# A change to a kernel

A Trainium2 kernel in raw Bass. Each change is traced through the code before it is run; then its result is given, and at the end why.

## The inputs

From the reference program:

~~~python
kernel_name = 'mk_xattn_ffn_d2_seqx_r8_85df9a'
~~~

The reference program's inputs, by name, type and shape:

~~~text
x: float32 [8, 256, 256]
ctx_2048: float32 [8, 1601, 256]
mask_1xSxS2_ff0: float32 [1, 256, 1601]
mask_BxS2_bf1: bool [8, 1601]
L0_xattn_Wq: float32 [256, 2048]
L0_xattn_bq: float32 [2048]
L0_xattn_Wk: float32 [256, 512]
L0_xattn_bk: float32 [512]
L0_xattn_Wv: float32 [256, 512]
L0_xattn_bv: float32 [512]
L0_xattn_Wo: float32 [2048, 256]
L0_xattn_qn_w: float32 [128]
L0_xattn_kn_w: float32 [128]
L0_ffn_A: float32 [64, 16, 256]
L0_ffn_B: float32 [64, 256, 16]
L0_ffn_W: float32 [256, 256]
L0_ffn_bias: float32 [256]
L1_xattn_Wq: float32 [256, 256]
L1_xattn_Wk: float32 [256, 64]
L1_xattn_Wv: float32 [256, 64]
L1_xattn_Wo: float32 [256, 256]
L1_ffn_w_gate: float32 [8, 256]
L1_ffn_w1: float32 [8, 704, 256]
L1_ffn_w2: float32 [8, 256, 704]
L1_ffn_w3: float32 [8, 704, 256]
~~~

## The kernel

This version passes the check below. Parts that the changes do not touch are left out, as marked.

~~~python
from contextlib import ExitStack
import concourse.bass as bass
from concourse import mybir
ALU = mybir.AluOpType
ACT = mybir.ActivationFunctionType
AX = mybir.AxisListType
F32 = mybir.dt.float32
F32R = mybir.dt.float32r
P = 128
B, S, H = 8, 256, 256
KC = H // P
QT = S // P
# ... lines 13 to 27 left out
        self.at = [{s: i for i, s in enumerate(s for s in part if s[0] in kinds)} for part in lists]
# ... lines 29 to 38 left out
    def before(self, part, b, step=None):
        n = 0 if step is None else self.at[part][step]
        return n if part == 0 else len(self.at[0]) + b * len(self.at[1]) + n
def stand(eng, passed):
    eng.sem_inc(passed, 1)
# ... lines 44 to 53 left out
def first_plan():
    tiles, per = G0 * HPG0 * QT, HPG0 * QT
    slots = [[] for _ in range(tiles + 2)]
    for g in range(G0):
        nxt, to = divmod(g + 1, G0)
        at = g * per
# ... lines 60 to 71 left out
    for t in range(tiles + 2):
        pair = t // 2 - 1
# ... lines 74 to 99 left out
        if t % 2 == 0 and pair >= 0:
            steps += [("norm", pair, 0, 0)]
        steps += late
    return with_negated(steps)
def first_attention(nc, x, out, ctxT, mask, wq, wkv, wo, bias, qn, kn):
# ... lines 105 to 108 left out
    TILES, PAIRS = G0 * HPG0 * QT, G0 * HPG0
    assert wq.shape[0] == G0
    C = 1
    with ExitStack() as ctx:
# ... lines 113 to 128 left out
        q_hi, q_lo = ([sb(f"{n}{i}", [P, HPG0, S], F32R) for i in range(2)] for n in ("q_hi", "q_lo"))
        prob = [sb(f"prob{i}", [P, SKP]) for i in range(PROBS)]
        pt_hi, pt_lo = (sb(n, [P, KT, S], F32R) for n in ("pt_hi", "pt_lo"))
# ... lines 132 to 134 left out
        heads = sb("heads", [P, HPG0, S])
        x_in = sb("x_in", [P, QT, H])
        x_out = sb("x_out", [P, QT, H])
        xT = sb("xT", [P, KC, S])
        rows = sb("rows", [P, S])
        ident = sb("ident", [P, P])
# ... lines 141 to 145 left out
        inv = sb("inv", [P, 2, 2])
# ... lines 147 to 174 left out
        def batches(eng, body):
            body(0, -1, [s for s in steps if s[-1]])
            if B > 1:
                with eng.Fori(0, B - 1) as b:
# ... lines 179 to 184 left out
        def _(sp):
            sp.sem_inc(x_stored, C)
# ... lines 187 to 233 left out
        def _(pool):
            for s in (wkv_split, v_split):
                pool.sem_inc(s, C)
# ... lines 237 to 240 left out
            nc.gpsimd.memset(ident[:, :], 0.0).then_inc(const_set, 1)
            pool.wait_ge(const_set, 2)
            nc.gpsimd.affine_select(out=ident[:, :], in_=ident[:, :], compare_op=ALU.not_equal, fill=1.0, base=0,
                                    pattern=[[-1, P]], channel_multiplier=1).then_inc(const_ok, 1)
            pool.wait_ge(const_ok, 2 + PROBS)
            def batch(part, b, _):
                for g, nxt in groups(part):
# ... lines 248 to 269 left out
                    nc.gpsimd.tensor_tensor(q3, q3, qrstd[:, :].unsqueeze(2).to_broadcast([P, QT * HPG0, HD0]),
# ... lines 271 to 278 left out
                    nc.gpsimd.tensor_tensor(k3, k3, krstd[:, :].unsqueeze(2).to_broadcast([P, KT, HD0]),
# ... lines 280 to 285 left out
        def _(pe):
            for s in (bank_full, pv_done):
                pe.sem_inc(s, C)
# ... lines 289 to 294 left out
            def batch(part, b, order):
                for step in order:
# ... lines 297 to 300 left out
                    if kind == "xt":
                        pe.wait_ge(x_norm, nb * QT + QT)
                        for c in range(KC):
                            for q in range(QT):
                                mm = nc.tensor.transpose(ps[:, c * S + q * P:c * S + (q + 1) * P],
                                                         q_raw[:, q, c * P:(c + 1) * P], ident[:, :])
# ... lines 307 to 326 left out
                    elif kind == "kt":
                        pe.wait_ge(k_norm, nb * G0 + n + 1)
                        for i, k in enumerate(KGROUPS[j]):
                            mm = nc.tensor.transpose(ps[:, i * P:(i + 1) * P], kv_raw[:, k, 0:HD0], ident[:, :])
                        mm.then_inc(bank_full, 1)
                    elif kind == "qt":
                        pe.wait_ge(q_norm, nb * G0 + n + 1)
                        for i in range(HPG0):
                            mm = nc.tensor.transpose(ps[:, i * P:(i + 1) * P], q_raw[:, j, i * HD0:(i + 1) * HD0],
                                                     ident[:, :])
                        mm.then_inc(bank_full, 1)
                    elif kind == "scores":
                        g, at = divmod(n, HPG0 * QT)
                        head, q = divmod(at, QT)
                        if at == 0 and j == 0:
# ... lines 342 to 351 left out
                    elif kind == "turn":
                        pe.wait_ge(exp_ok, b * TILES + n + 1)
                        for i, k in enumerate(KGROUPS[j]):
                            mm = nc.tensor.transpose(ps[:, i * P:(i + 1) * P], prob[n % PROBS][:, k * P:(k + 1) * P],
                                                     ident[:, :])
                        mm.then_inc(bank_full, 1)
                    elif kind == "pv":
                        g = n // HPG0
                        if j == 0:
                            pe.wait_ge(taken, b * PAIRS + n + C)
# ... lines 362 to 364 left out
                        for k in KGROUPS[j]:
                            mm = split_mm(ps_o[:, 0:S], (v_hi[g % 2][:, k, :], v_lo[g % 2][:, k, :]),
                                          (pt_hi[:, k, :], pt_lo[:, k, :]), k == 0, k == KT - 1)
                        mm.then_inc(pv_done, 1)
                    elif kind == "row":
                        pe.wait_ge(inv_ok, b * PAIRS + n + 1)
                        for q in range(QT):
                            mm = nc.tensor.matmul(ps[:, q * P:(q + 1) * P],
                                                  inv[:, n % 2, q:q + 1].to_broadcast([P, P]), ident[:, :],
                                                  start=True, stop=True)
                        mm.then_inc(bank_full, 1)
                    elif kind == "wo":
                        pe.wait_ge(taken, b * PAIRS + (n + 1) * HPG0 + C)
                        pe.wait_ge(wo_in, (b * G0 + n) * 16 + 16)
                        for q in range(QT):
                            for i in range(HPG0):
                                mm = nc.tensor.matmul(ps[:, q * H:(q + 1) * H], heads[:, i, q * P:(q + 1) * P],
# ... lines 382 to 385 left out
        def _(act):
            def batch(part, b, order):
                for step in order:
# ... lines 389 to 396 left out
                    elif kind == "vh":
                        is_free(act, part, b, ("kv", n, 6, nxt), 1)
                        if part:
                            act.wait_ge(pv_done, nb * PAIRS * 4 + (n - 1) * HPG0 * 4 + C)
                        nc.scalar.copy(v_hi[n % 2][:, :, :], kv_raw[:, :, HD0:]).then_inc(v_high, 1)
                    elif kind in ("kt", "qt", "turn"):
# ... lines 403 to 418 left out
                        else:
                            pair, q = divmod(n, QT)
                            if q == 0:
                                act.wait_ge(pv_done, (b * PAIRS + pair - 1) * 4 + j + 1 + C if pair
                                            else b * PAIRS * 4 + C)
# ... lines 424 to 430 left out
                    elif kind == "row":
                        ps = is_full(act, part, b, step)
                        act.wait_ge(taken, b * PAIRS + n + C)
                        nc.scalar.copy(rows[:, :], ps[:, 0:S]).then_inc(bank_free[ring.bank(part, step)], 1)
            batches(act, batch)
        @block.vector
        def _(dve):
            for s in (*bank_free, k_sum, taken):
                dve.sem_inc(s, C)
            dve.sem_inc(scored, C + 1)
# ... lines 441 to 443 left out
            def batch(part, b, order):
                for step in order:
                    kind, n, j, nxt = step
                    nb = b + nxt
                    free = bank_free[ring.bank(part, step)] if step in ring.at[part] else None
# ... lines 449 to 471 left out
                    elif kind == "kv":
# ... lines 473 to 479 left out
                        nc.vector.tensor_tensor(kv_raw[:, 2 * j:2 * j + w, :],
                                                ps[:, 0:w * 2 * HD0].rearrange("p (k d) -> p k d", k=w),
                                                bias_g[:, HPG0 * HD0:].unsqueeze(1).to_broadcast([P, w, 2 * HD0]),
# ... lines 483 to 541 left out
                    elif kind == "rinv":
# ... lines 543 to 547 left out
                        nc.vector.reciprocal(inv[:, n % 2, :], total[:, 2 * n % 4:2 * n % 4 + 2]).then_inc(inv_ok, 1)
                    elif kind == "norm":
                        dve.wait_ge(pv_done, (b * PAIRS + n) * 4 + 4 + C)
# ... lines 551 to 556 left out
                        nc.vector.tensor_tensor(heads[:, n % HPG0, :], ps_o[:, 0:S], rows[:, :],
                                                ALU.mult).then_inc(taken, 1)
                    elif kind == "wo":
# ... lines 560 to 567 left out
                        if n == G0 - 1:
                            is_free(dve, part, b, step, 1)
                            dve.sem_inc(x_done, 1)
# ... lines 571 to 575 left out
def first_ffn(nc, x, out, wa, wb, ww, bias, spent):
    TILES = B * S // P
# ... lines 578 to 582 left out
    with ExitStack() as ctx:
# ... lines 584 to 592 left out
        ident, half = sb("ident", [P, P]), sb("half", [P, 1])
# ... lines 594 to 623 left out
        def turns(eng, body):
            body(-1, [o for o in ORDER if o[2]])
            with eng.Fori(0, TILES // PER - 1) as i:
# ... lines 627 to 630 left out
        def _(sp):
            sp.sem_inc(stored, C)
# ... lines 633 to 638 left out
            with sp.Fori(1, TILES // PER) as i:
# ... lines 640 to 649 left out
        def _(pool):
# ... lines 651 to 653 left out
            nc.gpsimd.memset(ident[:, :], 0.0).then_inc(const_set, 1)
# ... lines 655 to 664 left out
        def _(pe):
            pe.sem_inc(zt_full, 2 * CC)
            pe.sem_inc(xt_full, CC)
            pe.sem_inc(y_full, PER)
# ... lines 669 to 735 left out
        def _(dve):
            for s in (xt_low, y_read):
                dve.sem_inc(s, C)
            dve.sem_inc(v_used, CC)
            dve.sem_inc(zt_low, CC)
# ... lines 741 to 745 left out
            NORM_LINKS, PICK_LINKS = 2, 9
            def turn(i, order):
# ... lines 748 to 750 left out
                for kind, n, nxt in order:
# ... lines 752 to 767 left out
                    elif kind == "pick":
                        at = t * PICK_LINKS
# ... lines 770 to 813 left out
HD1, NH1, G1, HPG1 = 16, 16, 4, 4
PAD = -3.0e38
def second_plan():
# ... lines 817 to 824 left out
    for t in range(tiles + 2):
        g, at = divmod(t, per)
        work = turns(g + 1).get(at, []) if g < G1 else []
        if g == G1 // 2:
            work = work + {0: [("ln", 0, 0, 1), ("xt", 0, 0, 1)], 1: [("qp", 0, 0, 1)], 2: [("kv", 0, 0, 1)],
                           4: [("kv", 0, 1, 1)], 6: [("kv", 0, 2, 1)], 7: [("kv", 0, 3, 1)]}.get(at, [])
# ... lines 831 to 840 left out
        steps += [("rows", t - tiles, 0, 0)] if t >= tiles else []
# ... lines 842 to 847 left out
        if t == tiles - 1:
            steps.append(("inv", 0, 0, 0))
        steps += maxima.get(t, [])
    return with_negated(steps + [("wo", 0, 0, 0), ("wo", 1, 0, 0)])
def second_attention(nc, x, out, ctxT, mask, alibi, wq, wkv, wo):
    steps = second_plan()
    TURN_BANKS, PROBS = 3, 3
    ring = Ring(steps, ("xt", "kv", "qp", "kt", "qt", "turn", "rows", "wo"), TURN_BANKS)
    TILES = NH1 * QT
    ROWS = 4 * HD1
    C = 1
    with ExitStack() as ctx:
# ... lines 860 to 871 left out
        qq = [sb(f"qq{i}", [P, HPG1, S], F32R) for i in range(2)]
        vv = sb("vv", [P, KT, G1, 2, HD1], F32R)
# ... lines 874 to 877 left out
        pt_hi, pt_lo = ([sb(f"{n}{i}", [P, KT, S], F32R) for i in range(2)] for n in ("pt_hi", "pt_lo"))
        heads = sb("heads", [P, HPG1, S])
        x_in, x_res, x_out, xn = (sb(n, [P, QT, H]) for n in ("x_in", "x_res", "x_out", "xn"))
        xT = sb("xT", [P, KC, S])
        ident, half = sb("ident", [P, P]), sb("half", [P, QT])
        top, negmax = sb("top", [P, 4, 2]), sb("negmax", [P, 4])
        total, inv = sb("total", [P, QT * HPG1 * G1]), sb("inv", [P, QT * HPG1 * G1])
        inv_rows = sb("inv_rows", [P, QT * HPG1 * G1, P // G1])
# ... lines 886 to 910 left out
        def batches(eng, body):
            body(0, -1, [s for s in steps if s[-1]])
            if B > 1:
                with eng.Fori(0, B - 1) as b:
# ... lines 915 to 918 left out
        def _(sp):
            sp.sem_inc(x_stored, C)
# ... lines 921 to 941 left out
        def _(pool):
            for s in (x_kept, ctx_used, q_low, v_split, k_low):
                pool.sem_inc(s, C)
# ... lines 945 to 947 left out
            nc.gpsimd.memset(ident[:, :], 0.0).then_inc(const_set, 1)
# ... lines 949 to 954 left out
            nc.gpsimd.affine_select(out=ident[:, :], in_=ident[:, :], compare_op=ALU.not_equal, fill=1.0, base=0,
                                    pattern=[[-1, P]], channel_multiplier=1).then_inc(const_ok, 1)
            for t in k_rows:
                nc.gpsimd.tensor_scalar(t[:, :, ROWS:ROWS + 2], place[:, :].unsqueeze(2).to_broadcast([P, KT, 2]),
# ... lines 959 to 967 left out
            def keys(b, g):
# ... lines 969 to 974 left out
                pool.wait_ge(k_high, (b * G1 + g) * 2 + 2)
# ... lines 976 to 978 left out
            def batch(part, b, _):
# ... lines 980 to 1005 left out
                pool.sem_inc(ctx_used, 1)
# ... lines 1007 to 1014 left out
                for i in range(G1):
                    v = kv_raw[:, :, P // 2 + i * HD1:P // 2 + (i + 1) * HD1]
                    nc.gpsimd.tensor_scalar(vv[:, :, i, 0, :], v, 1.0, None, ALU.mult).then_inc(v_high, 1)
                pool.wait_ge(v_high, nb * G1 + G1)
                for i in range(G1):
# ... lines 1020 to 1024 left out
        def _(pe):
            for s in (bank_full, pv_done):
                pe.sem_inc(s, C)
            pe.wait_ge(const_ok, 8 + PROBS)
            pe.wait_ge(w_in, 48)
            def batch(part, b, order):
                for step in order:
                    kind, n, j, nxt = step
                    nb = b + nxt
                    if kind in ("xt", "qp", "kv", "kt", "qt", "turn", "rows", "wo"):
                        ps = is_free(pe, part, b, step, 0)
                    if kind == "xt":
                        pe.wait_ge(x_norm, nb * QT + QT)
                        for c in range(KC):
                            for q in range(QT):
                                mm = nc.tensor.transpose(ps[:, c * S + q * P:c * S + (q + 1) * P],
                                                         xn[:, q, c * P:(c + 1) * P], ident[:, :])
# ... lines 1042 to 1057 left out
                    elif kind == "kt":
                        pe.wait_ge(k_low, (nb * G1 + n) * 2 + 2 + C)
                        for i, k in enumerate(KGROUPS[j]):
                            mm = nc.tensor.transpose(ps[:, i * P:(i + 1) * P], k_rows[n % 2][:, k, :], ident[:, :])
                        mm.then_inc(bank_full, 1)
                    elif kind == "qt":
                        pe.wait_ge(q_low, (nb * QT + QT) * 2 + C)
                        for i in range(HPG1):
                            mm = nc.tensor.transpose(ps[:, i * P:(i + 1) * P], q_rows[:, j, n * HPG1 + i, :],
                                                     ident[:, :])
# ... lines 1068 to 1082 left out
                    elif kind == "turn":
                        pe.wait_ge(exp_ok, b * TILES + n + 1)
                        for i, k in enumerate(KGROUPS[j]):
                            mm = nc.tensor.transpose(ps[:, i * P:(i + 1) * P], prob[n % PROBS][:, k * P:(k + 1) * P],
                                                     ident[:, :])
                        mm.then_inc(bank_full, 1)
                    elif kind == "pv":
                        if j == 0:
                            pe.wait_ge(taken, b * NH1 + n + C)
                            if n == 0:
                                pe.wait_ge(v_split, (b + 1) * G1 + C)
                        is_free(pe, part, b, ("turn", 2 * n + 1, j, 0), 1)
                        for k in KGROUPS[j]:
                            v = vv[:, k, :, :, :].rearrange("p g c d -> p (g c d)")
                            nc.tensor.matmul(ps_o[:, 0:S], v, pt_hi[n % 2][:, k, :], start=k == 0, stop=False)
                            mm = nc.tensor.matmul(ps_o[:, 0:S], v, pt_lo[n % 2][:, k, :], start=False,
                                                  stop=k == KT - 1)
                        mm.then_inc(pv_done, 1)
                    elif kind == "rows":
                        pe.wait_ge(inv_step, b + 1)
                        for i in range(2):
                            for q in range(QT):
                                at = (q * HPG1 + 2 * n + i) * G1
                                mm = nc.tensor.matmul(ps[:, i * S + q * P:i * S + (q + 1) * P],
                                                      inv_rows[:, at:at + G1, :].rearrange("p g r -> p (g r)"),
                                                      ident[:, :], start=True, stop=True)
                        mm.then_inc(bank_full, 1)
                    elif kind == "wo":
                        if n == 0:
                            for s in (("rows", 0, 0, 0), ("rows", 1, 0, 0)):
                                is_free(pe, part, b, s, 1)
                        for i in range(HPG1):
                            mm = nc.tensor.matmul(ps[:, 0:H], heads[:, i, n * P:(n + 1) * P], wo_s[:, i, :],
# ... lines 1116 to 1119 left out
        def _(act):
            act.sem_inc(taken, C)
            def batch(part, b, order):
                for step in order:
                    kind, n, j, nxt = step
                    nb = b + nxt
                    if kind in ("xt", "qp", "kv"):
# ... lines 1127 to 1133 left out
                        else:
                            if j == 0:
                                act.wait_ge(k_low, nb * G1 * 2 + C)
                                act.wait_ge(v_split, nb * G1 + C)
# ... lines 1138 to 1160 left out
                    elif kind == "exp":
# ... lines 1162 to 1165 left out
                        at = (q * HPG1 + head % HPG1) * G1 + head // HPG1
                        nc.scalar.activation(prob[n % PROBS][:, 0:SKC], prob[n % PROBS][:, 0:SKC], ACT.Exp,
                                             bias=negmax[:, n % 4:n % 4 + 1], scale=1.0,
                                             accum_out=total[:, at:at + 1]).then_inc(exp_ok, 1)
                    elif kind == "take":
# ... lines 1171 to 1174 left out
                        own = slice(g * P // G1, (g + 1) * P // G1)
                        nc.scalar.copy(heads[own, i, :], ps_o[own, 0:S]).then_inc(taken, 1)
            batches(act, batch)
        @block.vector
        def _(dve):
            for s in (*bank_free, mask_ok, inv_ok, x_done):
                dve.sem_inc(s, C)
            dve.sem_inc(scored, C + 1)
            nc.vector.memset(maskt[:, SK:], PAD)
            def batch(part, b, order):
                for step in order:
# ... lines 1186 to 1237 left out
                    elif kind == "inv":
                        dve.wait_ge(exp_ok, (b + 1) * TILES)
                        nc.vector.reciprocal(inv[:, :], total[:, :]).then_inc(inv_ok, 1)
                        dve.wait_ge(inv_ok, b + 1 + C)
                        nc.vector.tensor_copy(inv_rows[:, :, :], inv[:, :].unsqueeze(2).to_broadcast(
                            [P, QT * HPG1 * G1, P // G1])).then_inc(inv_step, 1)
                    elif kind == "rows":
# ... lines 1245 to 1248 left out
                    elif kind == "wo":
# ... lines 1250 to 1255 left out
                        if n == 1:
                            is_free(dve, part, b, ("wo", 0, 0, 0), 1)
                            is_free(dve, part, b, ("wo", 1, 0, 0), 1)
                            dve.sem_inc(x_done, 1)
            batches(dve, batch)
NE, INNER, TOP2 = 8, 704, 2
IT = -(-INNER // P)
# ... lines 1263 to 1266 left out
TOKENS = B * S
ROWS1 = 2 * P
WORK = TOKENS * TOP2 // ROWS1 + NE - 1
assert WORK % 2
def second_ffn(nc, x, out, wg, w13, w2, table, xs, ys):
    TILES = TOKENS // P
    BLK = 4
# ... lines 1274 to 1276 left out
    PAIRS = WORK // 2
    C = 1
    with ExitStack() as ctx:
# ... lines 1280 to 1286 left out
        W13, W2 = 2 * KC * IT * P, IT * H
        w_raw = [sb(f"w_raw{i}", [P, W13 + W2]) for i in range(2)]
        w13_raw = [w[:, 0:W13].rearrange("p (g c i) -> p g c i", g=2, c=KC) for w in w_raw]
        w2_raw = [w[:, W13:].rearrange("p (m h) -> p m h", m=IT) for w in w_raw]
        xT = w_raw[1][:, 0:BLK * H].rearrange("p (n c s) -> p n c s", n=BLK, c=KC)
        w13_hi, w13_lo = ([sb(f"{n}{i}", [P, 2, KC, IT * P], F32R) for i in range(2)] for n in ("w13_hi", "w13_lo"))
        w2_hi, w2_lo = ([sb(f"{n}{i}", [P, IT, H], F32R) for i in range(2)] for n in ("w2_hi", "w2_lo"))
        rows_s = [sb(f"rows{i}", [P, 2, H]) for i in range(2)]
        rT_hi, rT_lo = ([sb(f"{n}{i}", [P, KC, ROWS1], F32R) for i in range(2)] for n in ("rT_hi", "rT_lo"))
        gate = sb("gate", [P, BANKS, ROWS1])
        h_raw = sb("h_raw", [P, IT, ROWS1])
        h_hi, h_lo = ([sb(f"{n}{i}", [P, IT, ROWS1], F32R) for i in range(2)] for n in ("h_hi", "h_lo"))
        y_s = [sb(f"y{i}", [P, 2, H]) for i in range(2)]
        ident, half, zero = sb("ident", [P, P]), sb("half", [P, BLK]), sb("zero", [P, H])
# ... lines 1301 to 1304 left out
        first, second, keep, upto, since, slot, part = (
            sb(n, [P, NE, TILES]) for n in ("first", "second", "keep", "upto", "since", "slot", "part"))
# ... lines 1307 to 1309 left out
        number = sb("number", [P, WORK])
        before = sb("before", [P, WORK, NE])
        expert_f = sb("expert_f", [P, WORK])
        expert = sb("expert", [P, WORK], mybir.dt.int32)
# ... lines 1314 to 1323 left out
        (c_in, const_set, const_ok, zeroed, ln_step, var_ok, rstd_ok, x_norm, xt_full, xt_ok, l_full, route_step,
         kept, slots_full, known, placed, spread_out, rt_full, rt_high, rt_low, w_high, w13_low, w2_low, h_full,
         gate_ok, h_ok, h_high, h_split, y_full, y_read, value_step, added, summed, stored, sp_passed) = (
            sem(n) for n in ("c_in", "const_set", "const_ok", "zeroed", "ln_step", "var_ok", "rstd_ok", "x_norm",
                             "xt_full", "xt_ok", "l_full", "route_step", "kept", "slots_full", "known", "placed",
                             "spread_out", "rt_full", "rt_high", "rt_low", "w_high", "w13_low", "w2_low", "h_full",
                             "gate_ok", "h_ok", "h_high", "h_split", "y_full", "y_read", "value_step", "added",
# ... lines 1331 to 1336 left out
        def own(m):
            return slice(0, P) if m < IT - 1 else slice(P - REST, P)
# ... lines 1339 to 1342 left out
        def spread(ap, n):
            return ap.unsqueeze(2).to_broadcast([P, ap.shape[1], n])
# ... lines 1345 to 1348 left out
        def _(sp):
            for s in y_out:
                sp.sem_inc(s, C)
# ... lines 1352 to 1358 left out
            sp.dma_start(xs.rearrange("(p n) h -> p n h", p=P),
                         zero[:, :].unsqueeze(1).to_broadcast([P, WORK * 2, H])).then_inc(zeroed, 16)
# ... lines 1361 to 1365 left out
                sp.dma_start(rows_s[i][:, :, :], xs_t[bass.ds(j, 1)].rearrange("o p q h -> (o p) q h")).then_inc(
                    r_in[i], 16)
            def store_rows(j, i):
                sp.wait_ge(y_read, 2 * j + 2 + 2)
# ... lines 1370 to 1376 stand in the diff
                stand(sp, sp_passed)
                load_weights(j + 2, i)
# ... lines 1379 to 1395 stand in the diff
                sp.wait_ge(summed, BLK * (blk + 1))
                t = slice(blk * BLK, (blk + 1) * BLK)
                sp.dma_start(out[t].rearrange("t p h -> p t h"), acc[:, t, :]).then_inc(stored, 16)
            sp.wait_ge(stored, 16 * BLOCKS)
        @block.gpsimd
        def _(pool):
            pool.sem_inc(h_split, IT)
            nc.gpsimd.memset(zero[:, :], 0.0).then_inc(const_ok, 1)
            nc.gpsimd.memset(half[:, :], -0.5).then_inc(const_ok, 1)
            nc.gpsimd.memset(ident[:, :], 0.0).then_inc(const_set, 1)
# ... lines 1406 to 1408 left out
            nc.gpsimd.memset(h_raw[:, IT - 1, :], 0.0).then_inc(const_ok, 1)
            nc.gpsimd.iota(order[:, :], pattern=[[-1, NE]], base=NE - 1, channel_multiplier=0,
                           allow_small_or_imprecise_dtypes=True).then_inc(const_ok, 1)
            nc.gpsimd.iota(number[:, :], pattern=[[1, WORK]], base=0, channel_multiplier=0,
                           allow_small_or_imprecise_dtypes=True).then_inc(const_ok, 1)
            pool.wait_ge(const_set, 3)
            nc.gpsimd.affine_select(out=ident[:, :], in_=ident[:, :], compare_op=ALU.not_equal, fill=1.0, base=0,
# ... lines 1416 to 1429 left out
            def split(j, i):
                pool.wait_ge(w_high, 3 * j + 3)
                nc.gpsimd.tensor_tensor(w2_lo[i][:, :, :], w2_raw[i], f(w2_hi[i][:, :, :]),
                                        ALU.subtract).then_inc(w2_low, 1)
            def low(j, i, m):
                pool.wait_ge(h_high, j * IT + m + 1)
                nc.gpsimd.tensor_tensor(h_lo[i][:, m, :], h_raw[:, m, :], f(h_hi[i][:, m, :]),
                                        ALU.subtract).then_inc(h_split, 1)
            split(0, 0)
            low(0, 0, 0)
            low(0, 0, 1)
# ... lines 1441 to 1449 stand in the diff
                low(WORK - 1, 0, m)
            pool.wait_ge(y_out[0], 16 * (PAIRS + 1) + C)
            pool.wait_ge(y_out[1], 16 * PAIRS + C)
# ... lines 1453 to 1458 left out
        def _(pe):
            pe.sem_inc(y_full, 3)
# ... lines 1461 to 1468 left out
            for t in range(TILES):
# ... lines 1470 to 1472 left out
                for c in range(KC):
                    mm = nc.tensor.transpose(ps_h[:, t % BLK, 0, c * P:(c + 1) * P], xn[:, t, c * P:(c + 1) * P],
                                             ident[:, :])
# ... lines 1476 to 1489 left out
            def rows(j, i, pair):
                pe.wait_ge(r_in[i], pair * 16 + 16)
                pe.wait_ge(rt_low, j + C)
                for c in range(KC):
                    for q in range(2):
                        mm = nc.tensor.transpose(ps_x[:, c, q * P:(q + 1) * P], rows_s[i][:, q, c * P:(c + 1) * P],
                                                 ident[:, :])
                mm.then_inc(rt_full, 1)
            def hidden(j, i, m):
# ... lines 1499 to 1501 left out
                pe.wait_ge(h_ok, j * IT + m + 1)
                w = slice(m * P, (m + 1) * P)
                for g in range(2 if m < IT - 1 else 1):
                    for c in range(KC):
                        mm = split_mm(ps_h[:, (i * IT + m) % BANKS, g, :], (w13_hi[i][:, g, c, w], w13_lo[i][:, g, c, w]),
                                      (rT_hi[i][:, c, :], rT_lo[i][:, c, :]), c == 0, c == KC - 1)
                mm.then_inc(h_full, 1)
            def outputs(j, i):
                pe.wait_ge(w2_low, j + 1)
                for q in range(2):
                    pe.wait_ge(y_read, 2 * j + q + 1)
                    for m in range(IT):
                        if q == 0:
                            pe.wait_ge(h_split, j * IT + m + 1 + IT)
                        k = slice(q * P, (q + 1) * P)
                        mm = split_mm(ps_y[:, q, 0:H], (h_hi[i][:, m, k], h_lo[i][:, m, k]),
                                      (w2_hi[i][:, m, :], w2_lo[i][:, m, :]), m == 0, m == IT - 1)
                    mm.then_inc(y_full, 1)
            rows(0, 0, 0)
            hidden(0, 0, 0)
            hidden(0, 0, 1)
            with pe.Fori(0, PAIRS) as pair:
                for i in range(2):
                    j = pair * 2 + i
                    for m in range(2, IT):
                        hidden(j, i, m)
                        if m == 2:
                            rows(j + 1, 1 - i, pair + i)
# ... lines 1530 to 1532 left out
            for m in range(2, IT):
                hidden(WORK - 1, 0, m)
            outputs(WORK - 1, 0)
        @block.scalar
        def _(act):
            act.sem_inc(y_read, 2)
# ... lines 1539 to 1544 left out
            def split(j, i, pair, part):
                if part == 0:
                    act.wait_ge(w_in[i], pair * 32 + 32)
                if part < 2:
                    nc.scalar.copy(w13_hi[i][:, part, :, :], w13_raw[i][:, part, :, :]).then_inc(w_high, 1)
                else:
                    nc.scalar.copy(w2_hi[i][:, :, :], w2_raw[i]).then_inc(w_high, 1)
            def rows(j, i):
                act.wait_ge(rt_full, j + 1)
                nc.scalar.copy(rT_hi[i][:, :, :], ps_x[:, :, :]).then_inc(rt_high, 1)
            def silu(j, i, m):
                act.wait_ge(h_full, j * IT + m + 1)
                bank = (i * IT + m) % BANKS
                nc.scalar.activation(gate[own(m), bank, :], ps_h[0:own(m).stop - own(m).start, bank, 0, :],
                                     ACT.Silu).then_inc(gate_ok, 1)
            def high(j, i, m):
                act.wait_ge(h_ok, j * IT + m + 1 + BANKS)
                act.wait_ge(y_full, 2 * j + 1)
                nc.scalar.copy(h_hi[i][:, m, :], h_raw[:, m, :]).then_inc(h_high, 1)
            def results(j, i, pair):
                for q in range(2):
                    act.wait_ge(y_full, 2 * j + q + 1 + 3)
                    if q == 0:
                        act.wait_ge(y_out[i], pair * 16 + C)
                    nc.scalar.copy(y_s[i][:, q, :], ps_y[:, q, 0:H]).then_inc(y_read, 1)
            for part in range(3):
                split(0, 0, 0, part)
            rows(0, 0)
            for m in range(2):
                silu(0, 0, m)
                high(0, 0, m)
            with act.Fori(0, PAIRS) as pair:
# ... lines 1577 to 1596 stand in the diff
                high(WORK - 1, 0, m)
            results(WORK - 1, 0, PAIRS)
        @block.vector
        def _(dve):
            dve.sem_inc(h_ok, BANKS)
            dve.sem_inc(rt_low, C)
            dve.wait_ge(const_ok, 9)
            def statistics(blk):
                for n in range(BLK):
                    t = blk * BLK + n
                    nc.vector.bn_stats(ln6[:, n, :], acc[:, t, :]).then_inc(ln_step, 1)
                    dve.wait_ge(ln_step, 2 * t + 1)
                    nc.vector.bn_aggr(ln2[:, n, :], ln6[:, n, :]).then_inc(ln_step, 1)
# ... lines 1610 to 1632 left out
            link(nc.vector.tensor_tensor(key[:, :, :], key[:, :, :], order[:, :].unsqueeze(1).to_broadcast([P, TILES, NE]),
# ... lines 1634 to 1648 left out
            link(nc.vector.tensor_tensor(before[:, :, :], end[:, :].unsqueeze(1).to_broadcast([P, WORK, NE]),
# ... lines 1650 to 1660 left out
            def mult(j, i, m):
                bank = (i * IT + m) % BANKS
                dve.wait_ge(gate_ok, j * IT + m + 1)
                dve.wait_ge(h_split, j * IT + m + 1)
                nc.vector.tensor_tensor(h_raw[own(m), m, :], gate[own(m), bank, :],
                                        ps_h[own(m), bank, 1 if m < IT - 1 else 0, :], ALU.mult).then_inc(h_ok, 1)
            def split(j, i, part):
                dve.wait_ge(w_high, 3 * j + part + 1)
                nc.vector.tensor_tensor(w13_lo[i][:, part, :, :], w13_raw[i][:, part, :, :], f(w13_hi[i][:, part, :, :]),
                                        ALU.subtract).then_inc(w13_low, 1)
            def rows(j, i):
                dve.wait_ge(rt_high, j + 1)
                nc.vector.tensor_tensor(rT_lo[i][:, :, :], ps_x[:, :, :], f(rT_hi[i][:, :, :]),
                                        ALU.subtract).then_inc(rt_low, 1)
            def value_part(j, part):
                own_level = level[:, bass.ds(j, 1), :].rearrange("p o e -> p (o e)")
                if part == 0:
                    nc.vector.tensor_tensor(onehot[:, :, :], spread(own_level, NT),
                                            steps_s[:, :].unsqueeze(1).to_broadcast([P, NE, NT]),
                                            ALU.is_equal).then_inc(value_step, 1)
                elif part == 1:
                    dve.wait_ge(value_step, 3 * j + 1)
                    nc.vector.tensor_tensor(onehot[:, :, :], onehot[:, :, :],
                                            table_s[:, :].unsqueeze(1).to_broadcast([P, NE, NT]),
                                            ALU.mult).then_inc(value_step, 1)
                else:
                    dve.wait_ge(value_step, 3 * j + 2)
                    nc.vector.tensor_reduce(value[:, bass.ds(j, 1), :].rearrange("p o e -> p (o e)"), onehot[:, :, :],
                                            AX.X, ALU.add).then_inc(value_step, 1)
            def tile(pair, i, valued):
                j = pair * 2 + i
                mult(j, i, 2)
                split(j + 1, 1 - i, 0)
                mult(j, i, 3)
                rows(j + 1, 1 - i)
                mult(j, i, 4)
                split(j + 1, 1 - i, 1)
                mult(j, i, 5)
                for m in range(2):
                    mult(j + 1, 1 - i, m)
                if valued:
                    for part in range(3):
                        value_part(j, part)
            split(0, 0, 0)
            split(0, 0, 1)
            rows(0, 0)
            for m in range(2):
                mult(0, 0, m)
            with dve.Fori(0, TILES // 2) as pair:
                for i in range(2):
                    tile(pair, i, True)
            dve.wait_ge(value_step, 3 * TILES)
            link(nc.vector.tensor_reduce(total[:, :], value[:, :, :], AX.X, ALU.add))
            link(nc.vector.reciprocal(total[:, :], total[:, :]))
            link(nc.vector.tensor_tensor(value[:, :, :], value[:, :, :], spread(total[:, :], NE), ALU.mult))
            link(nc.vector.tensor_tensor(value[:, :, :], value[:, :, :], turned(keep), ALU.mult))
            link(nc.vector.tensor_reduce(total[:, :], value[:, :, :], AX.X, ALU.add))
            link(nc.vector.reciprocal(total[:, :], total[:, :]))
            link(nc.vector.tensor_tensor(value[:, :, :], value[:, :, :], spread(total[:, :], NE), ALU.mult))
            for k, chosen in enumerate((first, second)):
                link(nc.vector.tensor_tensor(key[:, :, :], value[:, :, :], turned(chosen), ALU.mult))
                link(nc.vector.tensor_reduce(weight[:, k, :], key[:, :, :], AX.X, ALU.add))
            with dve.Fori(TILES // 2, PAIRS) as pair:
                for i in range(2):
                    tile(pair, i, False)
            for m in range(2, IT):
                mult(WORK - 1, 0, m)
            for t in range(TILES):
                if t % BLK == 0:
                    dve.wait_ge(back_in[t // BLK], 16 * TOP2 * BLK)
                for k in range(TOP2):
# ... lines 1732 to 1735 left out
def network(nc, x, mask_q, mask_k, ctxT, wq0, wkv0, wo0, bias0, qn, kn, wa, wb, ww, bias_f, alibi, wq1, wkv1, wo1,
            wg, w13, w2, table, out):
    def rows(name):
        return nc.dram_tensor(name, (B, S, H), F32, kind="Internal").ap()
    def tiles(a):
        return a.rearrange("b (t p) h -> (b t) p h", p=P)
    def ordered(name):
        return nc.dram_tensor(name, (WORK * ROWS1, H), F32, kind="Internal").ap()
    x1, x2, x3 = rows("x1"), rows("x2"), rows("x3")
# ... lines 1745 to 1754 left out
def kernel(**inputs):
# ... lines 1756 to 1765 left out
    w13 = np.zeros((NE, 2, H, IT * P), f32)
# ... lines 1767 to 1769 left out
    w2T = np.zeros((NE, IT * P, H), f32)
    w2T[:, :whole] = w2[:, :, :whole].transpose(0, 2, 1)
    w2T[:, -REST:] = w2[:, :, whole:].transpose(0, 2, 1)
    wo1 = np.repeat(a["L1_xattn_Wo"].reshape(G1, HPG1, 1, HD1, H), 2, axis=2)
    slopes = f32(2.0 ** -0.5) ** np.arange(1, NH1 + 1, dtype=f32)
    alibi = np.zeros((S, NH1, 2), f32)
    alibi[:, :, 0] = slopes
    alibi[:, :, 1] = -slopes * np.arange(S, dtype=f32)[:, None]
    logits = np.arange(Q_MIN, 1)
    table = np.stack([np.floor(np.exp(logits / float(Q_IN)) * 65536.0), logits]).astype(f32)
    arrays = {
        "x": a["x"],
        "mask_q": a["mask_1xSxS2_ff0"].reshape(S, SK),
# ... lines 1783 to 1799 left out
        "w13": w13.reshape(NE, 2, KC, P, IT * P).transpose(0, 3, 1, 2, 4),
        "w2": w2T.reshape(NE, IT, P, H).transpose(0, 2, 1, 3),
# ... lines 1802 to 1809 left out
    args["out"] = nc.dram_tensor("out_0", (B, S, H), F32, kind="ExternalOutput").ap()
    network(nc, **args)
    return _run(nc, [feeds], core_ids=[0]).results[0]["out_0"]
~~~

## The check

Each version is built for the chip and then run in the instruction-level simulator with its race detector on. The run must end, and the outputs must be finite and agree with the reference within bounds. A version can fail by a data race, a semaphore race, a deadlock, NaN or inf, wrong values, a read of memory that it has not written, or a refusal by the build. The simulator fills memory that was never written with NaN and refuses most reads of bytes that still belong to an earlier tile.

## Change 1, to the kernel above

~~~diff
--- before.py
+++ after.py
@@ -1370,7 +1370,7 @@
                 stand(sp, sp_passed)
                 sp.dma_start(ys_t[bass.ds(j, 1)].rearrange("o p q h -> (o p) q h"), y_s[i][:, :, :]).then_inc(
                     y_out[i], 16)
-            def tile(j, i):
+            def refill(j, i):
                 sp.wait_ge(w13_low, 2 * j + 2)
                 stand(sp, sp_passed)
                 sp.wait_ge(w2_low, j + 1)
@@ -1379,17 +1379,19 @@
                 sp.wait_ge(rt_full, j + 1)
                 stand(sp, sp_passed)
                 load_rows(j + 2, i)
-                store_rows(j, i)
             sp.wait_ge(known, 1)
             for j in range(2):
                 load_weights(j, j)
             sp.wait_ge(spread_out, 16 * TOP2 * TILES)
             for j in range(2):
                 load_rows(j, j)
+            refill(0, 0)
             with sp.Fori(0, PAIRS - 1) as pair:
                 for i in range(2):
-                    tile(pair * 2 + i, i)
-            tile(WORK - 3, 0)
+                    j = pair * 2 + i
+                    refill(j + 1, 1 - i)
+                    store_rows(j, i)
+            store_rows(WORK - 3, 0)
             store_rows(WORK - 2, 1)
             store_rows(WORK - 1, 0)
             for blk in range(BLOCKS):
@@ -1441,9 +1443,10 @@
             with pool.Fori(0, PAIRS) as pair:
                 for i in range(2):
                     j = pair * 2 + i
-                    for m in range(2, IT):
+                    low(j, i, 2)
+                    split(j + 1, 1 - i)
+                    for m in range(3, IT):
                         low(j, i, m)
-                    split(j + 1, 1 - i)
                     for m in range(2):
                         low(j + 1, 1 - i, m)
             for m in range(2, IT):
@@ -1577,20 +1580,19 @@
                 for i in range(2):
                     j = pair * 2 + i
                     silu(j, i, 2)
-                    split(j + 1, 1 - i, pair + i, 0)
+                    split(j + 1, 1 - i, pair + i, 2)
                     high(j, i, 2)
                     silu(j, i, 3)
                     rows(j + 1, 1 - i)
                     high(j, i, 3)
-                    split(j + 1, 1 - i, pair + i, 1)
-                    silu(j, i, 4)
-                    high(j, i, 4)
-                    split(j + 1, 1 - i, pair + i, 2)
-                    silu(j, i, 5)
-                    high(j, i, 5)
+                    for m in range(4, IT):
+                        silu(j, i, m)
+                        high(j, i, m)
                     for m in range(2):
                         silu(j + 1, 1 - i, m)
                         high(j + 1, 1 - i, m)
+                    for part in range(2):
+                        split(j + 2, i, pair + 1, part)
                     results(j, i, pair)
             for m in range(2, IT):
                 silu(WORK - 1, 0, m)
~~~

### Trace

1. The diff, hunk by hunk.
   - SP: `tile` becomes `refill(j, i)`, which reloads weights and rows for work j+2 and no longer calls `store_rows`. `refill(0, 0)` goes in front of the loop, and each trip does `refill(j + 1, 1 - i)` then `store_rows(j, i)`. `tile(WORK - 3, 0)` becomes `store_rows(WORK - 3, 0)`. Touched: w_raw, rows_s, y_s, sems w13_low, w2_low, rt_full, sp_passed, w_in, r_in, y_read, y_out.
   - Pool: `split(j + 1, 1 - i)` moves up, between `low(j, i, 2)` and the other `low` calls. Touched: w2_lo, h_lo, w_high, w2_low, h_high, h_split.
   - ACT: in trip j, `split(j+1, ..., 2)` now comes first. Parts 0 and 1 move to the end of the trip and are made for work j+2 (`split(j + 2, i, pair + 1, part)`). Touched: w13_hi, w2_hi, w_in, w_high. The hunk begins inside `act.Fori`, so the lines before it are unchanged.

2. Constants. TOKENS is 2048, so WORK = 2048·2/256 + 7 = 23, PAIRS = 11, IT = 6, and loop trips run j = 0..21.

3. SP loads. Works 0 and 1 come from `load_weights(j, j)`. `refill(0, 0)` loads work 2. The loop has PAIRS − 1 = 10 pairs, j = 0..19, so refill(1..20) loads works 3..22. Stores are 0..19 in the loop, then 20, 21, 22. Every work in 0..22 is loaded once and stored once, so the SP bookkeeping adds up.

4. Does the earlier refill overwrite weights still being read? It waits `w13_low, 2 * j + 2` and `w2_low, j + 1`. Those count the two DVE subtractions and the Pool subtraction that read w_raw[i] after the ACT copies. That holds as long as the w_high numbers name the intended copies, which depends on the ACT order.

5. ACT order. The prologue is `for part in range(3): split(0, 0, 0, part)`, giving w_high = 3 and covering work 0 only. Trip j = 0 (pair 0, i = 0) issues `split(1, 1, 0, 2)`, and at its end `split(2, 0, 1, 0)` and `split(2, 0, 1, 1)`. Trip j = 1 issues part 2 of work 2, then parts 0 and 1 of work 3. Who issues parts 0 and 1 of work 1? No printed call does: the prologue stops at work 0 and the loop's first part 0 is for work 2.

6. Consequence for the wait inside `split`: `if part == 0: act.wait_ge(w_in[i], pair * 32 + 32)`. Only part 0 waits on w_in. For work 1 that wait on `w_in[1] >= 32` has gone with part 0. The first trip reaches `nc.scalar.copy(w2_hi[i][:, :, :], w2_raw[i])` with i = 1, reading `w_raw[1][:, W13:]`, which `load_weights(1, 1)` writes by DMA.

7. Is that DMA ordered before the copy some other way? ACT has waited on w_in[0] for work 0, on rt_full, h_full and h_ok for work 0, and on y_full. rt_full 1 follows PE's `r_in[0] >= 16`, a rows DMA. SP issues that DMA after the weight loads, but issue order is not completion. The Trainium skill's DMA page says that only the full completion count shows that data has landed, and that DMAs on one queue are not ordered with each other. The body of `load_weights` and some PE lines are left out. Among printed lines, nothing ahead of this copy observes w_in[1]. The copy of w2_raw[1] therefore races with the load.

8. Could a late prologue wait cover it? The printed prologue passes `i = 0` in every split, so it names w_in[0] only. The race stays.

9. The next link: DVE `split(1, 1, 0)` waits `w_high, 3 * j + part + 1` = 4. The part 2 copy raises w_high from 3 to 4 and meets that wait, although it wrote w2_hi[1]. DVE then reads w13_hi[1][:, 0], which nobody in this phase has written, and w13_raw[1], again with no w_in[1] wait behind it. This comes after the ACT copy, because it needs that copy's increment.

10. Further on in trip 0: DVE `split(1, 1, 1)` needs w_high ≥ 5. ACT's next increments are after `high(0, 0, 5)`, which waits `h_ok, 0 + 5 + 1 + BANKS`. h_ok starts at BANKS and DVE has done mult for m = 0..4, giving BANKS + 5. `mult(j, i, 5)` stands behind `split(j + 1, 1 - i, 1)` in DVE's order. DVE waits for ACT and ACT for DVE, a cycle on every schedule if the run gets that far.

11. Pool in trip 0: `split(1, 1)` waits w_high ≥ 6 and stops at 4, holding up `low(0, 0, 3)`. It belongs to the same stall and adds no earlier fault.

12. Last trip, j = 21: `split(23, 1, 11, 0)` would wait w_in[1] ≥ 11·32 + 32 = 384. Slot 1 holds works 1, 3, ..., 21, eleven loads; at the 32 per load that the passing wait formula implies, that is 352. This is a second hang, and work 23 does not exist. On slot 0, j = 20 waits 384 and has twelve loads (0..22), so it is met.

13. New operands: the copies and subtractions keep their shapes and memories, and no buffer is added, so legality and space do not change.

14. Ranking. The ACT copy of w2_raw[1] is the first bad access of trip 0 and lacks its w_in[1] wait on every schedule. The read of unwritten w13_hi[1] follows it, and the w_high/h_ok cycle follows that. With the race detector on, the forecast is a data race between the weight load of work 1 and ACT's copy. The nearest alternative is the deadlock, should the race go unreported before the engines stop.

Verdict before the run: it fails with a data race (chance of passing: 2 in 100).

### Result

The version read memory that it had not written, or went out of bounds.

~~~text
RuntimeError: Attempt to read data for sbuf tensor f1_w13_hi1 (id: 139) accessed memory that's potentially conflicting with
  - a1_qq1 (line 861, 
~~~

## Trying a fix

Steps 5 and 9 hold this fault: the cut message's `f1_w13_hi1` is the unfilled `w13_hi[1]`, over bytes of `a1_qq1`, line 861. ACT's prologue must supply work 1's parts 0 and 1, keeping `w_high` order; the same shift's overrun, step 12, is mended by peeling the last pair.

~~~diff
--- before.py
+++ after.py
@@ -1577,5 +1577,7 @@
                 silu(0, 0, m)
                 high(0, 0, m)
-            with act.Fori(0, PAIRS) as pair:
+            for part in range(2):
+                split(1, 1, 0, part)
+            def trips(pair, ahead):
                 for i in range(2):
                     j = pair * 2 + i
@@ -1592,7 +1594,10 @@
                         silu(j + 1, 1 - i, m)
                         high(j + 1, 1 - i, m)
-                    for part in range(2):
+                    for part in range(2 if i < ahead else 0):
                         split(j + 2, i, pair + 1, part)
                     results(j, i, pair)
+            with act.Fori(0, PAIRS - 1) as pair:
+                trips(pair, 2)
+            trips(PAIRS - 1, 1)
             for m in range(2, IT):
                 silu(WORK - 1, 0, m)
~~~

The prologue waits for `w_in[1]` at 32 and brings `w_high` to 5, so each part of work w is again copy 3w + part + 1. The peeled pair copies parts 0 and 1 of work 22 only, ending at 69 copies. `refill(j)` precedes `store_rows(j - 1, ...)`, so ACT's wait at the end of trip j closes no cycle. The remaining risk lies in left-out lines of PE and `load_weights`, or a fault hidden by the first. Chance of passing: 88 in 100.

The patched version passed the check.

The pass confirms that filling `w13_hi[1]` before the loop and skipping work 23 together satisfy the check. It does not prove the `range(2 if i < ahead else 0)` hunk by itself, since no run tested it alone, and the patched version was not run on a chip. The patch cures the fault. It keeps the moved refills and copies, and adds no wait beyond those inside the restored `split` calls.

## Why change 1 failed

The deciding rule comes from the code: `w_high` counts copies without naming them, so ACT must issue them in the order 0, 1, 2 per work. Before the change each trip issued all three parts of work j + 1, which protected DVE's reads. After it, no call copies parts 0 and 1 of work 1, and the copy of part 2 raises `w_high` to the value that DVE takes for part 0. That most reads of bytes which still belong to an earlier tile are refused is the checker's rule. The likely reader is DVE's `split(1, 1, 0)`.

A chip would be harmed too: the wait passes equally, DVE subtracts leftover bytes, and the semaphore cycle of step 10 then stops the engines.

The trace in hindsight. Step 14 went wrong: "the forecast is a data race between the weight load of work 1 and ACT's copy". Step 9 had already reached the reported read, and step 14 ranked it second. Step 14 also names the deadlock as the nearest alternative, although its own order puts the unwritten read before the cycle.

Step 14 assumed that the missing `w_in[1]` wait would be what the check reports. The load of work 1 is issued before the rows loads and all of work 0's matmuls. ACT's copy came before DVE's read of `w13_hi[1]` in this run, and the cut message names no race, so the run does not bear out the race that steps 7 and 8 assert. The read of `w13_hi[1]` needs no timing: no copy in the printed ACT order has written it when `w_high` reaches 4. With that race not borne out, this read should have gone first.

The counts of steps 10 and 12 hold. The patched version has neither the missing wait, the cycle nor the extra split: work 1's part 0 waits on `w_in[1]` in the prologue, and `trips(PAIRS - 1, 1)` omits work 23.

To carry over. When producer calls are shifted one trip earlier in a loop, check that the prologue makes the calls which the first trip no longer makes, and recount which call gives each value of the shared semaphore. Rank a read that no instruction has written before it above a race that the trace has not established.
